# Prefetching the recurrence phase's weights during the graph-attention phase, with the DVE start-up order of both phases adjusted

A Trainium2 kernel in raw Bass, reviewed for correctness before it was run.

## The reference

~~~python
import numpy as np
import jax
import jax.numpy as jnp
def _softmax(x, axis=-1):
    return jax.nn.softmax(x, axis=axis)
def _gelu(x):
    return jax.nn.gelu(x, approximate=True)
def _silu(x):
    return jax.nn.silu(x)
def _sigmoid(x):
    return jax.nn.sigmoid(x)
def _layernorm(x, axis=-1, eps=1e-05):
    m = jnp.mean(x, axis=axis, keepdims=True)
    v = jnp.var(x, axis=axis, keepdims=True)
    return (x - m) / jnp.sqrt(v + eps)
def _scatter_add(tgt, idx, src, axis=0):
    return tgt.at[idx].add(src)
def _segment_sum(src, seg, n):
    return jax.ops.segment_sum(src, seg, n)
kernel_name = 'mk_adj_preln_d4_adj_r2_3ebd68'
def setup_inputs(seed: int=0):
    np.random.seed(seed)
    _w = jnp.asarray
    def _rec_inputs():
        import jax
        import jax.numpy as jnp
        _gk = jax.random.key(seed)
        x = -0.0002928 + 1 * jax.random.normal(jax.random.fold_in(_gk, 1), (128, 64, 256), jnp.float32)
        _a = jax.random.bernoulli(jax.random.fold_in(_gk, 2), 0.0625, (64, 64))
        _a = jnp.logical_or(_a, jnp.swapaxes(_a, -1, -2))
        _a = jnp.logical_or(_a, jnp.eye(64, dtype=bool))
        _af = _a.astype(jnp.float32)
        adj = _af
        return (x, adj)
    x, adj = _rec_inputs()
    def _L0_gnn_setup():
        import jax, jax.numpy as jnp
        import numpy as np
        B, N, D, H = (4, 1024, 256, 8)
        HD = D // H
        key = jax.random.key(seed)
        ks = jax.random.split(key, 10)
        x = jax.random.normal(ks[0], (B, N, D), dtype=jnp.float32)
        adj = (jax.random.uniform(ks[1], (N, N)) < 0.1).astype(jnp.float32)
        s = 1.0 / np.sqrt(D)
        Wq = jax.random.normal(ks[2], (D, D), dtype=jnp.float32) * s
        Wk = jax.random.normal(ks[3], (D, D), dtype=jnp.float32) * s
        Wv = jax.random.normal(ks[4], (D, D), dtype=jnp.float32) * s
        Wo = jax.random.normal(ks[5], (D, D), dtype=jnp.float32) * s
        bq = jnp.zeros((D,), jnp.float32)
        bk = jnp.zeros((D,), jnp.float32)
        bv = jnp.zeros((D,), jnp.float32)
        bo = jnp.zeros((D,), jnp.float32)
        return {'x': x, 'adj': adj, 'Wq': Wq, 'bq': bq, 'Wk': Wk, 'bk': bk, 'Wv': Wv, 'bv': bv, 'Wo': Wo, 'bo': bo}
    _L0_gnn_all = _L0_gnn_setup()
    _L0_gnn_in = {k: v for k, v in _L0_gnn_all.items() if k in ('Wq', 'bq', 'Wk', 'bk', 'Wv', 'bv', 'Wo', 'bo')}
    del _L0_gnn_all
    def _L1_gnn_setup():
        import jax, jax.numpy as jnp
        import numpy as np
        B, N, D, H = (16, 1025, 256, 8)
        LN_EPS = 1e-05
        def _make_mask(key, n):
            n_proto = n - 1
            adj = jax.random.bernoulli(key, 0.03, (n_proto, n_proto)).astype(jnp.float32)
            adj = jnp.clip(adj + adj.T + jnp.eye(n_proto, dtype=jnp.float32), 0.0, 1.0)
            mask = jnp.zeros((n, n), dtype=jnp.float32)
            mask = mask.at[0, :].set(1.0).at[:, 0].set(1.0)
            mask = mask.at[1:, 1:].set(adj)
            return mask
        key = jax.random.key(seed)
        ks = jax.random.split(key, 7)
        s = 1.0 / np.sqrt(D)
        return {'x': jax.random.normal(ks[0], (B, N, D), dtype=jnp.float32), 'w_qkv': jax.random.uniform(ks[1], (D, 3 * D), dtype=jnp.float32, minval=-s, maxval=s), 'w_proj': jax.random.uniform(ks[2], (D, D), dtype=jnp.float32, minval=-s, maxval=s), 'b_proj': jnp.zeros((D,), dtype=jnp.float32), 'ln_gamma': jnp.ones((D,), dtype=jnp.float32), 'ln_beta': jnp.zeros((D,), dtype=jnp.float32), 'attn_mask': _make_mask(ks[3], N)}
    _L1_gnn_all = _L1_gnn_setup()
    _L1_gnn_in = {k: v for k, v in _L1_gnn_all.items() if k in ('w_qkv', 'w_proj', 'b_proj', 'ln_gamma', 'ln_beta')}
    del _L1_gnn_all
    def _L2_gnn_setup():
        import jax, jax.numpy as jnp
        import numpy as np
        ALPHA = 0.2
        key = jax.random.key(seed)
        k0, k1, k2, k3 = jax.random.split(key, 4)
        B, N, C, F = (64, 512, 256, 256)
        x = jax.random.normal(k0, (B, N, C), dtype=jnp.float32)
        W = jax.random.normal(k1, (C, F), dtype=jnp.float32) * (1.414 / np.sqrt(C + F))
        a = jax.random.normal(k2, (2 * F, 1), dtype=jnp.float32) * (1.414 / np.sqrt(2 * F + 1))
        beta = jnp.ones((1,), dtype=jnp.float32)
        mask = (jax.random.uniform(k3, (N, N)) < 0.3).astype(jnp.float32)
        return {'x': x, 'W': W, 'a': a, 'beta': beta, 'mask': mask}
    _L2_gnn_all = _L2_gnn_setup()
    _L2_gnn_in = {k: v for k, v in _L2_gnn_all.items() if k in ('W', 'a', 'beta')}
    del _L2_gnn_all
    def _L3_gnn_setup():
        import jax, jax.numpy as jnp
        import numpy as np
        B, N, D, T = (64, 128, 256, 3)
        def _lin(v, W, b):
            return jnp.einsum('...i,oi->...o', v, W) + b
        key = jax.random.key(seed)
        ks = jax.random.split(key, 12)
        s2 = 1.0 / np.sqrt(2 * D)
        s1 = 1.0 / np.sqrt(D)
        return {'x': jax.random.normal(ks[0], (B, N, D), jnp.float32), 'in_mat': jax.random.uniform(ks[1], (N, N), jnp.float32) / N, 'out_mat': jax.random.uniform(ks[2], (N, N), jnp.float32) / N, 'w3_w': jax.random.normal(ks[3], (D, 2 * D), jnp.float32) * s2, 'w3_b': jnp.zeros((D,), jnp.float32), 'u3_w': jax.random.normal(ks[4], (D, D), jnp.float32) * s1, 'u3_b': jnp.zeros((D,), jnp.float32), 'w4_w': jax.random.normal(ks[5], (D, 2 * D), jnp.float32) * s2, 'w4_b': jnp.zeros((D,), jnp.float32), 'w5_w': jax.random.normal(ks[6], (D, 2 * D), jnp.float32) * s2, 'w5_b': jnp.zeros((D,), jnp.float32), 'u5_w': jax.random.normal(ks[7], (D, D), jnp.float32) * s1, 'u5_b': jnp.zeros((D,), jnp.float32)}
    _L3_gnn_all = _L3_gnn_setup()
    _L3_gnn_in = {k: v for k, v in _L3_gnn_all.items() if k in ('w3_w', 'w3_b', 'u3_w', 'u3_b', 'w4_w', 'w4_b', 'w5_w', 'w5_b', 'u5_w', 'u5_b')}
    del _L3_gnn_all
    return {'x': x, 'adj': adj, 'L0_gnn_Wq': _L0_gnn_in['Wq'], 'L0_gnn_bq': _L0_gnn_in['bq'], 'L0_gnn_Wk': _L0_gnn_in['Wk'], 'L0_gnn_bk': _L0_gnn_in['bk'], 'L0_gnn_Wv': _L0_gnn_in['Wv'], 'L0_gnn_bv': _L0_gnn_in['bv'], 'L0_gnn_Wo': _L0_gnn_in['Wo'], 'L0_gnn_bo': _L0_gnn_in['bo'], 'L1_gnn_w_qkv': _L1_gnn_in['w_qkv'], 'L1_gnn_w_proj': _L1_gnn_in['w_proj'], 'L1_gnn_b_proj': _L1_gnn_in['b_proj'], 'L1_gnn_ln_gamma': _L1_gnn_in['ln_gamma'], 'L1_gnn_ln_beta': _L1_gnn_in['ln_beta'], 'L2_gnn_W': _L2_gnn_in['W'], 'L2_gnn_a': _L2_gnn_in['a'], 'L2_gnn_beta': _L2_gnn_in['beta'], 'L3_gnn_w3_w': _L3_gnn_in['w3_w'], 'L3_gnn_w3_b': _L3_gnn_in['w3_b'], 'L3_gnn_u3_w': _L3_gnn_in['u3_w'], 'L3_gnn_u3_b': _L3_gnn_in['u3_b'], 'L3_gnn_w4_w': _L3_gnn_in['w4_w'], 'L3_gnn_w4_b': _L3_gnn_in['w4_b'], 'L3_gnn_w5_w': _L3_gnn_in['w5_w'], 'L3_gnn_w5_b': _L3_gnn_in['w5_b'], 'L3_gnn_u5_w': _L3_gnn_in['u5_w'], 'L3_gnn_u5_b': _L3_gnn_in['u5_b']}
def reference(x, adj, L0_gnn_Wq, L0_gnn_bq, L0_gnn_Wk, L0_gnn_bk, L0_gnn_Wv, L0_gnn_bv, L0_gnn_Wo, L0_gnn_bo, L1_gnn_w_qkv, L1_gnn_w_proj, L1_gnn_b_proj, L1_gnn_ln_gamma, L1_gnn_ln_beta, L2_gnn_W, L2_gnn_a, L2_gnn_beta, L3_gnn_w3_w, L3_gnn_w3_b, L3_gnn_u3_w, L3_gnn_u3_b, L3_gnn_w4_w, L3_gnn_w4_b, L3_gnn_w5_w, L3_gnn_w5_b, L3_gnn_u5_w, L3_gnn_u5_b):
    import jax
    import jax.numpy as jnp
    def _L0_gnn_ref(x, adj, Wq, bq, Wk, bk, Wv, bv, Wo, bo):
        import jax, jax.numpy as jnp
        import numpy as np
        B, N, D, H = (4, 1024, 256, 8)
        HD = D // H
        b, n, d = x.shape
        q = (x @ Wq + bq).reshape(b, n, H, HD)
        k = (x @ Wk + bk).reshape(b, n, H, HD)
        v = (x @ Wv + bv).reshape(b, n, H, HD)
        scores = jnp.einsum('bqhd,bkhd->bhqk', q, k) / jnp.sqrt(jnp.float32(HD))
        scores = scores + (1.0 - adj)[None, None, :, :] * -1000000000.0
        attn = jax.nn.softmax(scores, axis=-1)
        out = jnp.einsum('bhqk,bkhd->bqhd', attn, v).reshape(b, n, d)
        return out @ Wo + bo
    def _L1_gnn_ref(x, w_qkv, w_proj, b_proj, ln_gamma, ln_beta, attn_mask):
        import jax, jax.numpy as jnp
        import numpy as np
        B, N, D, H = (16, 1025, 256, 8)
        LN_EPS = 1e-05
        def _make_mask(key, n):
            n_proto = n - 1
            adj = jax.random.bernoulli(key, 0.03, (n_proto, n_proto)).astype(jnp.float32)
            adj = jnp.clip(adj + adj.T + jnp.eye(n_proto, dtype=jnp.float32), 0.0, 1.0)
            mask = jnp.zeros((n, n), dtype=jnp.float32)
            mask = mask.at[0, :].set(1.0).at[:, 0].set(1.0)
            mask = mask.at[1:, 1:].set(adj)
            return mask
        b, n, d = x.shape
        hd = d // H
        scale = hd ** (-0.5)
        qkv = (x @ w_qkv).reshape(b, n, 3, H, hd).transpose(2, 0, 3, 1, 4)
        q, k, v = (qkv[0], qkv[1], qkv[2])
        attn = jnp.einsum('bhnd,bhmd->bhnm', q, k) * scale
        attn = jnp.where(attn_mask[None, None] == 0, -jnp.inf, attn)
        attn = jax.nn.softmax(attn, axis=-1)
        o = jnp.einsum('bhnm,bhmd->bhnd', attn, v).transpose(0, 2, 1, 3).reshape(b, n, d)
        o = o @ w_proj + b_proj
        mu = jnp.mean(o, axis=-1, keepdims=True)
        var = jnp.mean(jnp.square(o - mu), axis=-1, keepdims=True)
        ln = (o - mu) * jax.lax.rsqrt(var + LN_EPS) * ln_gamma + ln_beta
        return o + ln
    def _L2_gnn_ref(x, W, a, beta, mask):
        import jax, jax.numpy as jnp
        import numpy as np
        ALPHA = 0.2
        F_ = W.shape[1]
        h = jnp.einsum('bnc,cf->bnf', x, W)
        a1, a2 = (a[:F_, 0], a[F_:, 0])
        s1 = jnp.einsum('bnf,f->bn', h, a1)
        s2 = jnp.einsum('bnf,f->bn', h, a2)
        e = jax.nn.leaky_relu(s1[:, :, None] + s2[:, None, :], negative_slope=ALPHA)
        e = e * mask[None, :, :]
        att = jax.nn.softmax(e, axis=2)
        h_prime = jnp.einsum('bij,bjf->bif', att, h)
        return jax.nn.elu(h_prime + beta * h)
    def _L3_gnn_ref(x, in_mat, out_mat, w3_w, w3_b, u3_w, u3_b, w4_w, w4_b, w5_w, w5_b, u5_w, u5_b):
        import jax, jax.numpy as jnp
        import numpy as np
        B, N, D, T = (64, 128, 256, 3)
        def _lin(v, W, b):
            return jnp.einsum('...i,oi->...o', v, W) + b
        h = x
        for _ in range(T):
            a_in = jnp.einsum('nm,bmd->bnd', in_mat, h)
            a_out = jnp.einsum('nm,bmd->bnd', out_mat, h)
            av = jnp.concatenate([a_in, a_out], axis=-1)
            z = jax.nn.sigmoid(_lin(av, w3_w, w3_b) + _lin(h, u3_w, u3_b))
            r = jax.nn.sigmoid(_lin(av, w4_w, w4_b) + _lin(h, u3_w, u3_b))
            hv = jnp.tanh(_lin(av, w5_w, w5_b) + _lin(r * h, u5_w, u5_b))
            h = (1.0 - z) * h + z * hv
        return h
    h = jnp.maximum(_layernorm(x, axis=-1), 0.0)
    x = x + _L0_gnn_ref(h, adj, L0_gnn_Wq, L0_gnn_bq, L0_gnn_Wk, L0_gnn_bk, L0_gnn_Wv, L0_gnn_bv, L0_gnn_Wo, L0_gnn_bo)
    h = jnp.maximum(_layernorm(x, axis=-1), 0.0)
    x = x + _L1_gnn_ref(h, L1_gnn_w_qkv, L1_gnn_w_proj, L1_gnn_b_proj, L1_gnn_ln_gamma, L1_gnn_ln_beta, adj)
    h = jnp.maximum(_layernorm(x, axis=-1), 0.0)
    x = x + _L2_gnn_ref(h, L2_gnn_W, L2_gnn_a, L2_gnn_beta, adj)
    h = jnp.maximum(_layernorm(x, axis=-1), 0.0)
    x = x + _L3_gnn_ref(h, adj, adj, L3_gnn_w3_w, L3_gnn_w3_b, L3_gnn_u3_w, L3_gnn_u3_b, L3_gnn_w4_w, L3_gnn_w4_b, L3_gnn_w5_w, L3_gnn_w5_b, L3_gnn_u5_w, L3_gnn_u5_b)
    return x
_drawn_inputs = setup_inputs
def setup_inputs(seed=0):
    import zlib
    import numpy as np
    out = dict(_drawn_inputs(seed))
    spreads = {'L0_gnn_bq': (0.0, 0.778),
     'L0_gnn_bk': (0.0, 0.8),
     'L0_gnn_bv': (0.0, 0.1),
     'L0_gnn_bo': (0.0, 0.1),
     'L1_gnn_b_proj': (0.0, 0.1),
     'L1_gnn_ln_gamma': (1.0, 0.2),
     'L1_gnn_ln_beta': (0.0, 0.1),
     'L3_gnn_w3_b': (0.0, 0.356),
     'L3_gnn_u3_b': (0.0, 0.447),
     'L3_gnn_w4_b': (0.0, 0.8),
     'L3_gnn_w5_b': (0.0, 0.278),
     'L3_gnn_u5_b': (0.0, 0.1)}
    factors = {'L2_gnn_a': 7.924}
    for name, (base, spread) in spreads.items():
        noise = np.random.default_rng([zlib.crc32(name.encode()), seed]).standard_normal(out[name].shape)
        drawn = base * np.exp(spread * noise) if base else spread * noise
        out[name] = jnp.asarray(drawn.astype(out[name].dtype))
    for name, factor in factors.items():
        out[name] = (out[name] * factor).astype(out[name].dtype)
    return out
~~~

## The kernel before

This version passed the check below.

Parts that the change does not touch are left out, as marked.

~~~python
import concourse.bass as bass
from concourse import mybir
from contextlib import ExitStack
import numpy as np
F32 = mybir.dt.float32
F32R = mybir.dt.float32r
ALU = mybir.AluOpType
ACT = mybir.ActivationFunctionType
AX = mybir.AxisListType
B, N, D = 128, 64, 256
HEADS = 8
HD = D // HEADS
P = 128
EPS = 1e-5
ALPHA = 0.2
TILES = B * N // P
CT = 4
CW = CT * P
CHUNKS = TILES // CT
FT = D // P
BANK = 512
STEPS = 3
MASKED = -3e38
# ... lines 24 to 32 left out
class Phase(ExitStack):
    def __init__(self, nc):
        super().__init__()
        self.handles = []
        self.callback(self.clear, nc)
    def semaphore(self, nc, name):
        self.handles.append(nc.alloc_semaphore(name))
# ... lines 40 to 45 left out
class Parts:
    def __init__(self, ctx, nc, name, shape):
        self.hi = ctx.enter_context(nc.sbuf_tensor(name + "_hi", shape, F32R))
        self.lo = ctx.enter_context(nc.sbuf_tensor(name + "_lo", shape, F32R))
def product(pe, out, stationary, moving, begins=True, ends=True):
    terms = []
    for s, m in zip(stationary, moving):
        terms += [(s[0], m[0]), (s[0], m[1]), (s[1], m[0])]
    for n, (s, m) in enumerate(terms):
        last = pe.matmul(out, s, m, start=(begins and n == 0),
                         stop=(ends and n == len(terms) - 1))
# ... lines 57 to 59 left out
def spread_rows(ap, times):
    return ap.rearrange("(a n) -> a n", a=1).to_broadcast([times, ap.shape[0]])
def load_columns(ap):
    return ap.rearrange("(f p) -> p f", p=P)
class LayerNorm:
    def __init__(self, nc, ctx, tag, x, ident, transposed=True):
        def sb(name, shape, dt=F32):
            return ctx.enter_context(nc.sbuf_tensor(f"{tag}_{name}", shape, dt))
        def sem(name):
            return ctx.semaphore(nc, f"{tag}_{name}")
        self.x, self.ident = x, ident
        self.stats = sb("stats", [P, CT, 6])
        self.mean_var = sb("mean_var", [P, CT, 2])
# ... lines 73 to 89 left out
    def dve_carry(self, dve, sem, count):
        dve.wait_ge(sem, count)
        dve.memset(self.carrier[:], 0.0)
    def dve_stats(self, dve, c):
        for t in range(CT):
            last = dve.bn_stats(self.stats[:, t, :], self.x[:, bass.ds(c * CT + t, 1), :])
# ... lines 96 to 104 left out
    def pool_rstd(self, pool, c):
# ... lines 106 to 109 left out
        pool.tensor_tensor(self.rstd[:], self.var_eps[:], self.minus_half[:], ALU.pow)\
            .then_inc(self.rstd_ready, 1)
    def dve_normalise(self, dve, c):
        dve.wait_ge(self.rstd_ready, c + 1)
        wait(dve, self.xT_ready, c * FT)
# ... lines 115 to 119 left out
    def pe_transpose(self, pe, c, f, bank):
        pe.wait_ge(self.xn_ready, c + 1)
        for t in range(CT):
            last = pe.transpose(bank[:, t * P:(t + 1) * P], self.xn[:, t, f * P:(f + 1) * P], self.ident[:])
        last.then_inc(self.xT_ready, 1)
    def act_high(self, act, c, f, bank):
# ... lines 126 to 131 left out
def attention_phase(nc, tag, x, ident, psum, w, first_load=None, tail_norm=None):
    scores, ring = psum
    R = P // HD
    SCALE = float(np.float32(1.0) / np.sqrt(np.float32(HD)))
    BEGIN = 3
    with Phase(nc) as ctx:
        def sb(name, shape, dt=F32):
            return ctx.enter_context(nc.sbuf_tensor(f"{tag}_{name}", shape, dt))
        def sem(name):
            return ctx.semaphore(nc, f"{tag}_{name}")
        ln = LayerNorm(nc, ctx, tag, x, ident)
        hT = ln.hT
        names = ["q", "k", "v", "o"]
        parts = {n: Parts(ctx, nc, f"{tag}_w{n}", [P, FT, D]) for n in names}
        stage = sb("stage", [P, len(names), FT, D])
        mask = sb("mask", [P, N])
# ... lines 148 to 160 left out
        if tail_norm:
# ... lines 162 to 168 left out
            beta = sb("beta", [P, D])
        w_loaded = [sem(f"w{n}_loaded") for n in names]
        small_loaded = sem("small_loaded")
        w_hi_ready = sem("w_hi_ready")
# ... lines 173 to 205 left out
        X_CUTS = [0, 1, 3, CHUNKS]
        small = [(adj2[0:N, :], w["adj"]), (adj2[N:P, :], w["adj"]), (out_bias[:], spread_rows(w["bo"], P))]
        if "bq" in w:
            small += [(col_bias[:, n, :], load_columns(w[b])) for n, b in enumerate(("bq", "bk", "bv"))]
        if tail_norm:
            small += [(gamma[:], spread_rows(tail_norm["gamma"], P)), (beta[:], spread_rows(tail_norm["beta"], P))]
# ... lines 212 to 219 left out
        with nc.Block() as block:
            @block.sync
            def _(sp):
                if first_load is not None:
                    xs = first_load.rearrange("b n d -> (b n) d").rearrange("(t p) d -> p t d", p=P)
                    sp.dma_start(x[:, 0:CT, :], xs[:, 0:CT, :]).then_inc(x_loaded[0], 16)
                for n, name in enumerate(names[:3]):
                    sp.dma_start(stage[:, n, :, :], w["w" + name]).then_inc(w_loaded[n], 16)
                for dst, src in small:
                    sp.dma_start(dst, src).then_inc(small_loaded, 16)
                sp.dma_start(stage[:, 3, :, :], w["wo"]).then_inc(w_loaded[3], 16)
                if first_load is not None:
                    for n in (1, 2):
                        a, b = X_CUTS[n] * CT, X_CUTS[n + 1] * CT
                        sp.dma_start(x[:, a:b, :], xs[:, a:b, :]).then_inc(x_loaded[n], 16)
            @block.gpsimd
            def _(pool):
# ... lines 237 to 296 left out
            def _(act):
                for n in range(len(names)):
                    act.wait_ge(w_loaded[n], 16)
                    act.activation(parts[names[n]].hi[:], stage[:, n, :, :], ACT.Copy).then_inc(w_hi_ready, 1)
                if "bq" in w:
# ... lines 302 to 315 left out
                def body(i, par):
# ... lines 317 to 341 left out
                    if exists(i + 1):
                        c = i + 1
                        for n, dst in enumerate((qT, kT)):
                            for m in range(FT):
                                act.wait_ge(qk_ready, c * 2 * FT + n * FT + m + 1)
# ... lines 347 to 354 left out
            def _(dve):
# ... lines 356 to 358 left out
                chunk_loaded(0)
                ln.dve_stats(dve, 0)
                for n in range(len(names)):
                    dve.wait_ge(w_hi_ready, n + 1)
                    dve.tensor_tensor(parts[names[n]].lo[:], stage[:, n, :, :], f32(parts[names[n]].hi[:]),
                                      ALU.subtract).then_inc(w_lo_ready, 1)
                    if n == 0:
                        ln.dve_normalise(dve, 0)
                        dve.wait_ge(small_loaded, 16 * len(small))
                        if w["fill"] == "additive":
# ... lines 369 to 379 left out
                def mask_and_max(i, par, r):
                    dve.wait_ge(s_ready, i * R + r + 1)
                    dve.scalar_tensor_tensor(
                        sr(par, r), scores[:, r, :].rearrange("p (a k) -> p a k", k=N), SCALE,
                        mask[:].unsqueeze(1).to_broadcast([P, CT * 2, N]),
                        ALU.mult, ALU.add).then_inc(s_masked, 1)
# ... lines 386 to 402 left out
                def body(i, par):
                    if isinstance(i, int) and i == -1:
                        for f in range(FT):
                            ln.dve_low(dve, 0, f, ring[:, f, :])
                        chunk_loaded(1)
                        ln.dve_stats(dve, 1)
                        ln.dve_normalise(dve, 1)
                        return
                    if isinstance(i, int) and i == 0 and first_load is not None:
# ... lines 412 to 443 left out
                    if exists(i + 2):
                        ln.dve_stats(dve, i + 2)
                    if exists(i):
                        sums(i, par, 0)
# ... lines 448 to 476 left out
                    if exists(i + 2):
                        ln.dve_normalise(dve, i + 2)
                iterations(dve, body, 3 if tail_norm else 2)
            @block.tensor
            def _(pe):
# ... lines 482 to 484 left out
                def scores_of(i, r):
                    rows = slice(r * HD, (r + 1) * HD)
                    for t in range(CT):
                        for m in range(2):
                            for g in range(2):
                                tok = slice(t * P + g * N, t * P + (g + 1) * N)
                                last = pe.matmul(
                                    scores[g * N:(g + 1) * N, r, (2 * t + m) * N:(2 * t + m + 1) * N],
                                    qT[rows, m, tok], kT[rows, m, tok], start=True, stop=True)
                    last.then_inc(s_ready, 1)
# ... lines 495 to 500 left out
                def body(i, par):
# ... lines 502 to 520 left out
                    if exists(i - 1):
                        c = i - 1
                        for r in range(R):
# ... lines 524 to 528 left out
                            for t in range(CT):
                                last = pe.transpose(
                                    ring[:, r, t * P:(t + 1) * P],
                                    s[:, 1 - par, r, t, :, :].rearrange("p m k -> p (m k)"), ident[:])
                            last.then_inc(pT_ready, 1)
                    if exists(i + 1):
# ... lines 535 to 547 left out
                                        last = pe.matmul(
                                            ring[r * HD:(r + 1) * HD, 2 + m, tok],
                                            v[rows, 1 - par, t, g, r * HD:(r + 1) * HD],
                                            pT[rows, r, t, g * N:(g + 1) * N], start=True, stop=True)
                            last.then_inc(oT_ready, 1)
                    if exists(i + 1):
                        c = i + 1
                        for n, name in enumerate(("q", "k")):
                            if isinstance(i, int) and i == -1:
                                pe.wait_ge(w_lo_ready, n + 1)
                            if n == 0:
                                pe.wait_ge(ln.hT_lo_ready, FT * (c + 1))
                            elif isinstance(i, int) and i == 0:
                                pe.wait_ge(v_copied, 2)
                            for m in range(FT):
                                if n == 1 and exists(i - 1):
                                    pe.wait_ge(oT_lo_ready, (i - 1) * FT + m + 1)
                                product(pe, ring[:, 2 * n + m, :], columns(parts[name], m), hT_moving)\
                                    .then_inc(qk_ready, 1)
                iterations(pe, body, 2)
def graph_attention_phase(nc, x, ident, psum, a):
    wide, ring = psum
    WX = D + 2
    with Phase(nc) as ctx:
        def sb(name, shape, dt=F32):
            return ctx.enter_context(nc.sbuf_tensor(f"l2_{name}", shape, dt))
        def sem(name):
            return ctx.semaphore(nc, f"l2_{name}")
        ln = LayerNorm(nc, ctx, "l2", x, ident)
        hT = ln.hT
        w_ext = sb("w_ext", [P, FT, WX])
        w = Parts(ctx, nc, "l2_w", [P, FT, WX])
        wa2 = Parts(ctx, nc, "l2_wa2", [P, FT, P])
        a_rows = sb("a_rows", [P, 2, D])
        wa_terms = sb("wa_terms", [P, 2, FT, D])
        adj2 = sb("adj2", [P, N])
        beta = sb("beta", [P, 1])
        hw = sb("hw", [P, 2, CT, WX])
        e = sb("e", [P, CT, N])
        e_lrelu = sb("e_lrelu", [P, CT, N])
        mx = sb("mx", [P, CT])
# ... lines 589 to 594 left out
        y_pos = sb("y_pos", [P, CT, D])
        w_loaded = sem("w_loaded")
        small_loaded = sem("small_loaded")
        wa_steps = sem("wa_steps")
# ... lines 599 to 620 left out
        x_done = sem("x_done")
        BEGIN = 3
        def iterations(eng, body):
            for i in range(-1, BEGIN):
                body(i, i % 2)
            with eng.Fori(0, (CHUNKS - 3 - BEGIN) // 2) as j:
                body(j * 2 + BEGIN, 1)
                body(j * 2 + BEGIN + 1, 0)
            for i in range(CHUNKS - 3, CHUNKS + 1):
                body(i, i % 2)
        with nc.Block() as block:
            @block.sync
            def _(sp):
                sp.dma_start(w_ext[:, :, 0:D], a["L2_gnn_W"].rearrange("(k p) n -> p k n", p=P)).then_inc(w_loaded, 16)
                for n in range(2):
                    row = a["L2_gnn_a"][n * D:(n + 1) * D, :].rearrange("n a -> (n a)")
                    sp.dma_start(a_rows[:, n, :], spread_rows(row, P)).then_inc(small_loaded, 16)
                for g in range(2):
                    sp.dma_start(adj2[g * N:(g + 1) * N, :], a["adj"]).then_inc(small_loaded, 16)
                sp.dma_start(beta[:], spread_rows(a["L2_gnn_beta"], P)).then_inc(small_loaded, 16)
            @block.gpsimd
            def _(pool):
                ln.pool_setup(pool)
                pool.memset(att[:], 0.0).then_inc(att_cleared, 1)
                pool.wait_ge(att_cleared, 1)
                def body(i, par):
                    if isinstance(i, int) and i == -1:
                        ln.pool_rstd(pool, 0)
                        ln.pool_rstd(pool, 1)
                        return
                    if exists(i):
                        pool.wait_ge(e_max, i + 1)
                        pool.tensor_tensor(e[:], e[:], mx[:].unsqueeze(2).to_broadcast([P, CT, N]),
                                           ALU.subtract).then_inc(e_shifted, 1)
                    if exists(i + 2):
                        ln.pool_rstd(pool, i + 2)
                    if exists(i - 1):
                        c = i - 1
                        pool.wait_ge(y_read, (c + 1) * 2)
                        xc = x[:, bass.ds(c * CT, CT), :]
                        pool.tensor_tensor(xc, xc, y_pos[:], ALU.add).then_inc(x_plus_pos, 1)
# ... lines 662 to 679 left out
                            act.wait_ge(agg_ready, c * 2 + g + 1)
                            y = wide[:, 2 + g, 0:2 * D].rearrange("p (t c) -> p t c", t=2)
                            tiles = slice(2 * g, 2 * g + 2)
                            act.activation(y_pos[:, tiles, :], y, ACT.Relu)
                            act.activation(y_neg[:, tiles, :], y, ACT.Relu, scale=-1.0).then_inc(y_read, 1)
                        act.wait_ge(y_read, (c + 1) * 2)
                        act.activation(y_neg[:], y_neg[:], ACT.Exp, scale=-1.0).then_inc(y_exp_ready, 1)
                    if exists(i + 1):
                        for t in (0, 1):
                            copy_hw(i + 1, 1 - par, t)
                    if exists(i):
                        act.wait_ge(e_shifted, i + 1)
                        act.activation(e[:], e[:], ACT.Exp).then_inc(e_exp, 1)
                    if exists(i + 1):
                        for t in (2, 3):
                            copy_hw(i + 1, 1 - par, t)
                iterations(act, body)
            @block.vector
            def _(dve):
                ln.dve_stats(dve, 0)
                dve.wait_ge(att_cleared, 1)
                ln.dve_normalise(dve, 0)
                dve.wait_ge(w_loaded, 16)
                dve.wait_ge(small_loaded, 16 * 5)
                for n in range(2):
                    last = dve.tensor_tensor(wa_terms[:, n, :, :], w_ext[:, :, 0:D],
                                             a_rows[:, n, :].unsqueeze(1).to_broadcast([P, FT, D]), ALU.mult)
                last.then_inc(wa_steps, 1)
                dve.wait_ge(wa_steps, 1)
                for n in range(2):
                    last = dve.reduce_sum(w_ext[:, :, D + n], wa_terms[:, n, :, :], AX.X)
                last.then_inc(wa_steps, 1)
                dve.wait_ge(w_hi_ready, 1)
                dve.tensor_tensor(w.lo[:], w_ext[:], f32(w.hi[:]), ALU.subtract).then_inc(w_lo_ready, 1)
                dve.wait_ge(w_hi_ready, 2)
                dve.tensor_tensor(wa2.lo[:], w_ext[:, :, D + 1:D + 2].to_broadcast([P, FT, P]), f32(wa2.hi[:]),
                                  ALU.subtract).then_inc(w_lo_ready, 1)
                dve.tensor_scalar(beta_ident[:], ident[:], beta[:, 0:1], None, ALU.mult).then_inc(beta_ident_ready, 1)
                dve.wait_ge(beta_ident_ready, 1)
                def body(i, par):
                    if exists(i + 1):
                        for f in range(FT):
                            ln.dve_low(dve, i + 1, f, ring[:, f, :])
                    if isinstance(i, int) and i == -1:
                        ln.dve_stats(dve, 1)
                        ln.dve_normalise(dve, 1)
                        return
                    if exists(i):
# ... lines 728 to 742 left out
                    if exists(i + 2):
                        ln.dve_stats(dve, i + 2)
                    if exists(i):
                        dve.wait_ge(e_exp, i + 1)
# ... lines 747 to 756 left out
                    if exists(i + 2):
                        ln.dve_normalise(dve, i + 2)
                    if exists(i):
                        wait(dve, agg_ready, i * 2)
# ... lines 761 to 772 left out
            def _(pe):
# ... lines 774 to 776 left out
                def body(i, par):
# ... lines 778 to 791 left out
                    if exists(i):
                        pe.wait_ge(att_ready, i + 1)
                        for t in range(CT):
                            last = pe.transpose(ring[:, 3, t * P:(t + 1) * P],
                                                att[:, t, :, :].rearrange("p g j -> p (g j)"), ident[:])
                        last.then_inc(attT_ready, 1)
                    if exists(i + 2):
                        for f in range(FT):
                            ln.pe_transpose(pe, i + 2, f, ring[:, f, :])
                    if exists(i):
                        if exists(i + 1):
                            pe.wait_ge(hw_copied, (i + 2) * CT)
                        else:
                            pe.wait_ge(y_read, i * 2)
                        pe.wait_ge(attT_copied, i + 1)
                        for g in range(2):
                            for t in (2 * g, 2 * g + 1):
                                last = pe.matmul(wide[:, 2 + g, (t % 2) * D:(t % 2 + 1) * D], attT[:, t, :],
                                                 hw[:, par, t, 0:D], start=True, stop=True)
                            last.then_inc(agg_ready, 1)
                iterations(pe, body)
def recurrence_phase(nc, x, ident, psum, a, out):
    bank_a, bank_b = psum
    ring, high = bank_b, bank_a
    GROUPS = CHUNKS // 2
    HALVES = 2 * STEPS
    with Phase(nc) as ctx:
        def sb(name, shape, dt=F32):
            return ctx.enter_context(nc.sbuf_tensor(f"l3_{name}", shape, dt))
        def sem(name):
            return ctx.semaphore(nc, f"l3_{name}")
        ln = LayerNorm(nc, ctx, "l3", x, ident, transposed=False)
        mats = ["w3", "w4", "w5", "u3", "u5"]
        wT = {m: Parts(ctx, nc, f"l3_{m}", [P, FT, D]) for m in mats}
        w_stage = sb("w_stage", [P, 3, FT, 2 * D])
        u_stage = sb("u_stage", [P, 2, FT, D])
        b_stage = sb("b_stage", [P, 5, FT])
        bias = sb("bias", [P, 3, FT])
        adjT = sb("adjT", [P, P])
        adj = Parts(ctx, nc, "l3_adj", [P, P])
        h0 = [sb(f"h0_{q}", [P, FT, CW]) for q in "ab"]
        h = [sb(f"h_{q}", [P, FT, CW]) for q in "ab"]
        hp = [Parts(ctx, nc, f"l3_hp_{q}", [P, FT, CW]) for q in "ab"]
        tok = Parts(ctx, nc, "l3_tok", [P, CT, D])
        agg = Parts(ctx, nc, "l3_agg", [P, FT, CW])
        hu = sb("hu", [P, FT, CW])
        r = sb("r", [P, FT, CW])
        z = sb("z", [P, FT, CW])
        hv = sb("hv", [P, FT, CW])
        rh = sb("rh", [P, FT, CW])
        rhp = Parts(ctx, nc, "l3_rhp", [P, FT, CW])
        adj_cleared = sem("adj_cleared")
        adj_loaded = sem("adj_loaded")
        w_loaded = sem("w_loaded")
        b_loaded = sem("b_loaded")
        halves_added = sem("halves_added")
        b_ready = sem("b_ready")
        wT_ready = sem("wT_ready")
        wT_hi_ready = sem("wT_hi_ready")
        wT_lo_ready = sem("wT_lo_ready")
        tok_ready = sem("tok_ready")
        tok_hi_ready = sem("tok_hi_ready")
        tok_lo_ready = sem("tok_lo_ready")
        hu_ready = sem("hu_ready")
        hu_copied = sem("hu_copied")
        agg_ready = sem("agg_ready")
        agg_hi_ready = sem("agg_hi_ready")
        agg_lo_ready = sem("agg_lo_ready")
        r_ready = sem("r_ready")
        r_added = sem("r_added")
        r_done = sem("r_done")
        z_ready = sem("z_ready")
        z_added = sem("z_added")
        z_done = sem("z_done")
        rh_done = sem("rh_done")
# ... lines 867 to 879 left out
        stored = sem("stored")
        class Half:
            def __init__(self, g, k):
                fixed = isinstance(g, int)
                self.n = g * HALVES + k
# ... lines 885 to 902 left out
                        self.leaves = group * 2 - 1
                if self.k == 0 and not self.first:
                    self.left = group * 2 - 2
                self.later = group * (HALVES - 2) + self.k
                self.before_step = STEPS - 1 if self.k == 0 else (self.k - 1) // 2
                self.before_later = self.later
            def h_me(self):
                return h0[self.me] if self.step == 0 else h[self.me]
            def h_before(self):
                return h0[self.other] if self.before_step == 0 else h[self.other]
        def halves(eng, body):
            body(Half(0, 0))
            with eng.Fori(0, GROUPS - 1) as g:
                for k in range(1, HALVES + 1):
                    body(Half(g, k))
            for k in range(1, HALVES + 1):
                body(Half(GROUPS - 1, k))
        with nc.Block() as block:
            @block.sync
            def _(sp):
                for n, m in enumerate(("w3", "w4", "w5")):
                    sp.dma_start(w_stage[:, n, :, :], a[f"L3_gnn_{m}_w"].rearrange("(o p) i -> p o i", p=P))\
                        .then_inc(w_loaded, 16)
                for n, m in enumerate(("u3", "u5")):
                    sp.dma_start(u_stage[:, n, :, :], a[f"L3_gnn_{m}_w"].rearrange("(o p) i -> p o i", p=P))\
                        .then_inc(w_loaded, 16)
                for n, m in enumerate(mats):
                    sp.dma_start(b_stage[:, n, :], load_columns(a[f"L3_gnn_{m}_b"])).then_inc(b_loaded, 16)
                sp.wait_ge(adj_cleared, 1)
                for g in range(2):
                    sp.dma_start(adjT[g * N:(g + 1) * N, g * N:(g + 1) * N], a["adj"].rearrange("i j -> j i"))\
                        .then_inc(adj_loaded, 16)
                dst = out.rearrange("b n d -> (b n) d").rearrange("(t p) d -> p t d", p=P)
                with sp.Fori(0, CHUNKS) as c:
                    sp.wait_ge(x_done, c * 2 + 2)
                    sp.dma_start(dst[:, bass.ds(c * CT, CT), :], x[:, bass.ds(c * CT, CT), :]).then_inc(stored, 16)
                sp.wait_ge(stored, 16 * CHUNKS)
            @block.gpsimd
            def _(pool):
                ln.pool_setup(pool)
                pool.memset(adjT[:], 0.0).then_inc(adj_cleared, 1)
                ln.pool_rstd(pool, 0)
                with pool.Fori(1, CHUNKS) as c:
                    ln.pool_rstd(pool, c)
            @block.scalar
            def _(act):
                for n, m in enumerate(mats):
                    act.wait_ge(wT_ready, n + 1)
                    bank = ring[:, n, :] if n < 4 else high[:, 0, :]
# ... lines 952 to 988 left out
                            act.wait_ge(hv_ready, (n - 1) * FT + m + 1)
                            act.activation(hv[:, m, :], high[:, 2 + m, :], ACT.Tanh, bias=bias[:, 2, m:m + 1])\
                                .then_inc(hv_done, 1)
                    if s.enters is not None:
                        enter(s.enters, s.other)
                    for m in range(FT):
                        if not s.first:
                            act.wait_ge(h_done, (n - 1) * FT + m + 1)
                            if s.before_step < STEPS - 1:
                                act.activation(hp[s.other].hi[:, m, :], h[s.other][:, m, :], ACT.Copy)\
                                    .then_inc(h_hi_ready, 1)
                    for m in range(FT):
                        if not s.last:
                            act.wait_ge(r_added, n * FT + m + 1)
                            act.activation(r[:, m, :], r[:, m, :], ACT.Sigmoid, bias=bias[:, 1, m:m + 1])\
                                .then_inc(r_done, 1)
                enter(0, 0)
                halves(act, body)
            @block.vector
            def _(dve):
                ln.dve_stats(dve, 0)
                dve.wait_ge(w_loaded, 16 * 5)
                dve.tensor_tensor(w_stage[:, :, :, 0:D], w_stage[:, :, :, 0:D], w_stage[:, :, :, D:2 * D], ALU.add)\
                    .then_inc(halves_added, 1)
                ln.dve_normalise(dve, 0)
                dve.wait_ge(b_loaded, 16 * 5)
                for n, (wb, ub) in enumerate(((0, 3), (1, 3), (2, 4))):
                    dve.tensor_tensor(bias[:, n, :], b_stage[:, wb, :], b_stage[:, ub, :], ALU.add).then_inc(b_ready, 1)
                for n, m in enumerate(mats):
                    dve.wait_ge(wT_hi_ready, n + 1)
                    bank = ring[:, n, :] if n < 4 else high[:, 0, :]
                    dve.tensor_tensor(wT[m].lo[:], bank.rearrange("p (k o) -> p k o", k=FT), f32(wT[m].hi[:]),
                                      ALU.subtract).then_inc(wT_lo_ready, 1)
                dve.wait_ge(wT_hi_ready, 6)
                dve.tensor_tensor(adj.lo[:], adjT[:], f32(adj.hi[:]), ALU.subtract).then_inc(wT_lo_ready, 1)
                def enter(c, me):
                    for f in range(FT):
                        dve.wait_ge(h0_hi_ready, c * FT + f + 1)
                        dve.scalar_tensor_tensor(hp[me].lo[:, f, :], ring[:, 2 + f, :], 0.0,
                                                 f32(hp[me].hi[:, f, :]), ALU.max, ALU.subtract)\
                            .then_inc(h0_lo_ready, 1)
                def leave(c):
                    for q in range(2):
                        dve.wait_ge(final_ready, c * 2 + q + 1)
                        xc = x[:, bass.ds(c * CT + 2 * q, 2), :]
                        dve.tensor_tensor(xc, xc, ring[:, 2 + q, :].rearrange("p (t d) -> p t d", t=2),
                                          ALU.add).then_inc(x_done, 1)
                def body(s):
# ... lines 1037 to 1057 left out
                    if s.k == 1 and not s.stops:
                        ln.dve_stats(dve, s.chunk + 1)
                    if s.k == 2 and not s.stops:
                        ln.dve_normalise(dve, s.chunk + 2)
                    if s.k == 3 and not s.stops:
                        ln.dve_stats(dve, s.chunk + 2)
                    if not s.first:
                        dve.wait_ge(z_done, n * FT)
# ... lines 1066 to 1085 left out
                    if s.k == 5 and s.enters is not None:
                        ln.dve_normalise(dve, s.chunk + 2)
                    if not s.last:
                        for m in range(FT):
# ... lines 1090 to 1093 left out
                enter(0, 0)
                ln.dve_stats(dve, 1)
                ln.dve_normalise(dve, 1)
                halves(dve, body)
            @block.tensor
            def _(pe):
# ... lines 1100 to 1106 left out
                pe.wait_ge(halves_added, 1)
                for n, m in enumerate(mats):
                    bank = ring[:, n, :] if n < 4 else high[:, 0, :]
                    for k in range(FT):
                        for o in range(FT):
                            src = w_stage[:, n, o, k * P:(k + 1) * P] if n < 3 else u_stage[:, n - 3, o, k * P:(k + 1) * P]
                            last = pe.transpose(bank[:, k * D + o * P:k * D + (o + 1) * P], src, ident[:])
                    last.then_inc(wT_ready, 1)
                pe.wait_ge(wT_lo_ready, 6)
                def body(s):
                    n = s.n
                    if not s.last:
# ... lines 1119 to 1124 left out
                        for q in range(2):
                            for t in (2 * q, 2 * q + 1):
                                for f in range(FT):
                                    at = (t % 2) * D + f * P
                                    last = pe.transpose(ring[:, q, at:at + P],
                                                        s.h_me()[:, f, t * P:(t + 1) * P], ident[:])
                            last.then_inc(tok_ready, 1)
                        if s.step == 0:
# ... lines 1133 to 1141 left out
                        for m in range(FT):
                            product(pe, ring[:, 2 + m, :], columns(wT["u3"], m), moving(hp[s.me])).then_inc(hu_ready, 1)
                        pe.wait_ge(tok_lo_ready, (n + 1) * 2)
                        if not s.first:
# ... lines 1146 to 1152 left out
                    if not s.first:
                        pe.wait_ge(rh_lo_ready, n)
                        for m in range(FT):
                            product(pe, high[:, 2 + m, :], columns(wT["u5"], m), moving(rhp), begins=False)\
                                .then_inc(hv_ready, 1)
                    if s.enters is not None:
                        pe.wait_ge(hu_copied, (n + 1) * FT)
                        enter(s.enters)
                    if not s.last:
                        pe.wait_ge(agg_lo_ready, (n + 1) * FT)
                        for m in range(FT):
                            product(pe, ring[:, m, :], columns(wT["w4"], m), moving(agg)).then_inc(r_ready, 1)
                        for m in range(FT):
                            product(pe, high[:, m, :], columns(wT["w3"], m), moving(agg)).then_inc(z_ready, 1)
                        if not s.first:
                            pe.wait_ge(hv_done, n * FT)
                        for m in range(FT):
                            product(pe, high[:, 2 + m, :], columns(wT["w5"], m), moving(agg), ends=False)
                    if s.leaves is not None:
                        pe.wait_ge(h_done, n * FT)
# ... lines 1173 to 1178 left out
                        for q in range(2):
                            for t in (2 * q, 2 * q + 1):
                                for f in range(FT):
                                    at = (t % 2) * D + f * P
                                    last = pe.transpose(ring[:, 2 + q, at:at + P],
                                                        h[s.other][:, f, t * P:(t + 1) * P], ident[:])
                            last.then_inc(final_ready, 1)
                enter(0)
                halves(pe, body)
def build(nc, a, out):
    with ExitStack() as ctx:
        x = ctx.enter_context(nc.sbuf_tensor("x", [P, TILES, D], F32))
        ident = ctx.enter_context(nc.sbuf_tensor("ident", [P, P], F32))
        scores = ctx.enter_context(nc.psum_tensor("scores", [P, 4, BANK], F32))
        ring = ctx.enter_context(nc.psum_tensor("ring", [P, 4, BANK], F32))
        ident_steps = ctx.enter_context(nc.semaphore("ident_steps"))
        ctx.enter_context(nc.allow_non_contiguous_dma(reason="small transposed and replicated loads"))
        with nc.Block() as block:
            @block.gpsimd
            def _(pool):
                pool.memset(ident[:], 0.0).then_inc(ident_steps, 1)
                pool.wait_ge(ident_steps, 1)
                pool.affine_select(out=ident[:], in_=ident[:], compare_op=ALU.not_equal, fill=1.0, base=0,
                                   pattern=[[-1, P]], channel_multiplier=1).then_inc(ident_steps, 1)
                pool.wait_ge(ident_steps, 2)
        def rows(ap):
            return ap.rearrange("(k p) n -> p k n", p=P)
        adj = a["adj"]
        attention_phase(nc, "l0", x, ident, (scores, ring), dict(
            adj=adj, wq=rows(a["L0_gnn_Wq"]), wk=rows(a["L0_gnn_Wk"]), wv=rows(a["L0_gnn_Wv"]),
            wo=rows(a["L0_gnn_Wo"]), bq=a["L0_gnn_bq"], bk=a["L0_gnn_bk"], bv=a["L0_gnn_bv"],
            bo=a["L0_gnn_bo"], fill="additive"), first_load=a["x"])
        wqkv = rows(a["L1_gnn_w_qkv"])
        attention_phase(nc, "l1", x, ident, (scores, ring), dict(
            adj=adj, wq=wqkv[:, :, 0:D], wk=wqkv[:, :, D:2 * D], wv=wqkv[:, :, 2 * D:3 * D],
            wo=rows(a["L1_gnn_w_proj"]), bo=a["L1_gnn_b_proj"], fill="exclusive"),
            tail_norm=dict(gamma=a["L1_gnn_ln_gamma"], beta=a["L1_gnn_ln_beta"]))
        graph_attention_phase(nc, x, ident, (scores, ring), a)
        recurrence_phase(nc, x, ident, (scores, ring), a, out)
INPUTS = ["x", "adj", "L0_gnn_Wq", "L0_gnn_bq", "L0_gnn_Wk", "L0_gnn_bk", "L0_gnn_Wv", "L0_gnn_bv",
          "L0_gnn_Wo", "L0_gnn_bo", "L1_gnn_w_qkv", "L1_gnn_w_proj", "L1_gnn_b_proj", "L1_gnn_ln_gamma",
          "L1_gnn_ln_beta", "L2_gnn_W", "L2_gnn_a", "L2_gnn_beta", "L3_gnn_w3_w", "L3_gnn_w3_b",
          "L3_gnn_u3_w", "L3_gnn_u3_b", "L3_gnn_w4_w", "L3_gnn_w4_b", "L3_gnn_w5_w", "L3_gnn_w5_b",
          "L3_gnn_u5_w", "L3_gnn_u5_b"]
def kernel(**inputs):
    import numpy as np
    import concourse.bacc as bacc
    from concourse import mybir as mb
    from concourse.bass_utils import run_bass_kernel_spmd as run
    nc = bacc.Bacc("TRN2", target_bir_lowering=False, num_devices=1)
    arrays, handles = {}, {}
    for name in INPUTS:
        v = np.ascontiguousarray(inputs[name])
        arrays[f"in_{name}"] = v
        handles[name] = nc.dram_tensor(f"in_{name}", v.shape, mb.dt.from_np(v.dtype), kind="ExternalInput").ap()
    out = nc.dram_tensor("out_x", (B, N, D), mb.dt.float32, kind="ExternalOutput").ap()
    build(nc, handles, out)
    result = run(nc, [arrays], core_ids=[0])
    return result.results[0]["out_x"]
~~~

## The change

The recurrence phase used to begin by loading its three wide weight matrices, two square ones and five bias vectors, and its first transposes had to wait for those loads. The new class `RecurrenceWeights` owns the staging tensors and their two semaphores outside both phases, and the graph-attention phase's sync queue issues the loads after its own. The data is then on chip when the recurrence phase starts, so the vector engine adds the weight halves first and the tensor engine can begin its transposes sooner. In the graph-attention phase the first normalisation also moves ahead of the wait for the cleared `att` tile, which it does not use.

~~~diff
--- before.py
+++ after.py
@@ -564,9 +564,9 @@
                                     pe.wait_ge(oT_lo_ready, (i - 1) * FT + m + 1)
                                 product(pe, ring[:, 2 * n + m, :], columns(parts[name], m), hT_moving)\
                                     .then_inc(qk_ready, 1)
                 iterations(pe, body, 2)
-def graph_attention_phase(nc, x, ident, psum, a):
+def graph_attention_phase(nc, x, ident, psum, a, next_weights):
     wide, ring = psum
     WX = D + 2
     with Phase(nc) as ctx:
         def sb(name, shape, dt=F32):
@@ -637,8 +637,9 @@
                     sp.dma_start(a_rows[:, n, :], spread_rows(row, P)).then_inc(small_loaded, 16)
                 for g in range(2):
                     sp.dma_start(adj2[g * N:(g + 1) * N, :], a["adj"]).then_inc(small_loaded, 16)
                 sp.dma_start(beta[:], spread_rows(a["L2_gnn_beta"], P)).then_inc(small_loaded, 16)
+                next_weights.load(sp)
             @block.gpsimd
             def _(pool):
                 ln.pool_setup(pool)
                 pool.memset(att[:], 0.0).then_inc(att_cleared, 1)
@@ -696,10 +697,10 @@
                 iterations(act, body)
             @block.vector
             def _(dve):
                 ln.dve_stats(dve, 0)
+                ln.dve_normalise(dve, 0)
                 dve.wait_ge(att_cleared, 1)
-                ln.dve_normalise(dve, 0)
                 dve.wait_ge(w_loaded, 16)
                 dve.wait_ge(small_loaded, 16 * 5)
                 for n in range(2):
                     last = dve.tensor_tensor(wa_terms[:, n, :, :], w_ext[:, :, 0:D],
@@ -809,9 +810,26 @@
                                 last = pe.matmul(wide[:, 2 + g, (t % 2) * D:(t % 2 + 1) * D], attT[:, t, :],
                                                  hw[:, par, t, 0:D], start=True, stop=True)
                             last.then_inc(agg_ready, 1)
                 iterations(pe, body)
-def recurrence_phase(nc, x, ident, psum, a, out):
+class RecurrenceWeights:
+    def __init__(self, nc, ctx, a):
+        self.w = ctx.enter_context(nc.sbuf_tensor("l3_w_stage", [P, 3, FT, 2 * D], F32))
+        self.u = ctx.enter_context(nc.sbuf_tensor("l3_u_stage", [P, 2, FT, D], F32))
+        self.b = ctx.enter_context(nc.sbuf_tensor("l3_b_stage", [P, 5, FT], F32))
+        self.w_loaded = ctx.enter_context(nc.semaphore("l3_w_loaded"))
+        self.b_loaded = ctx.enter_context(nc.semaphore("l3_b_loaded"))
+        self.a = a
+    def load(self, sp):
+        for n, m in enumerate(("w3", "w4", "w5")):
+            sp.dma_start(self.w[:, n, :, :], self.a[f"L3_gnn_{m}_w"].rearrange("(o p) i -> p o i", p=P))\
+                .then_inc(self.w_loaded, 16)
+        for n, m in enumerate(("u3", "u5")):
+            sp.dma_start(self.u[:, n, :, :], self.a[f"L3_gnn_{m}_w"].rearrange("(o p) i -> p o i", p=P))\
+                .then_inc(self.w_loaded, 16)
+        for n, m in enumerate(("w3", "w4", "w5", "u3", "u5")):
+            sp.dma_start(self.b[:, n, :], load_columns(self.a[f"L3_gnn_{m}_b"])).then_inc(self.b_loaded, 16)
+def recurrence_phase(nc, x, ident, psum, a, weights, out):
     bank_a, bank_b = psum
     ring, high = bank_b, bank_a
     GROUPS = CHUNKS // 2
     HALVES = 2 * STEPS
@@ -822,11 +840,9 @@
             return ctx.semaphore(nc, f"l3_{name}")
         ln = LayerNorm(nc, ctx, "l3", x, ident, transposed=False)
         mats = ["w3", "w4", "w5", "u3", "u5"]
         wT = {m: Parts(ctx, nc, f"l3_{m}", [P, FT, D]) for m in mats}
-        w_stage = sb("w_stage", [P, 3, FT, 2 * D])
-        u_stage = sb("u_stage", [P, 2, FT, D])
-        b_stage = sb("b_stage", [P, 5, FT])
+        w_stage, u_stage, b_stage = weights.w, weights.u, weights.b
         bias = sb("bias", [P, 3, FT])
         adjT = sb("adjT", [P, P])
         adj = Parts(ctx, nc, "l3_adj", [P, P])
         h0 = [sb(f"h0_{q}", [P, FT, CW]) for q in "ab"]
@@ -841,10 +857,9 @@
         rh = sb("rh", [P, FT, CW])
         rhp = Parts(ctx, nc, "l3_rhp", [P, FT, CW])
         adj_cleared = sem("adj_cleared")
         adj_loaded = sem("adj_loaded")
-        w_loaded = sem("w_loaded")
-        b_loaded = sem("b_loaded")
+        w_loaded, b_loaded = weights.w_loaded, weights.b_loaded
         halves_added = sem("halves_added")
         b_ready = sem("b_ready")
         wT_ready = sem("wT_ready")
         wT_hi_ready = sem("wT_hi_ready")
@@ -919,16 +934,8 @@
                 body(Half(GROUPS - 1, k))
         with nc.Block() as block:
             @block.sync
             def _(sp):
-                for n, m in enumerate(("w3", "w4", "w5")):
-                    sp.dma_start(w_stage[:, n, :, :], a[f"L3_gnn_{m}_w"].rearrange("(o p) i -> p o i", p=P))\
-                        .then_inc(w_loaded, 16)
-                for n, m in enumerate(("u3", "u5")):
-                    sp.dma_start(u_stage[:, n, :, :], a[f"L3_gnn_{m}_w"].rearrange("(o p) i -> p o i", p=P))\
-                        .then_inc(w_loaded, 16)
-                for n, m in enumerate(mats):
-                    sp.dma_start(b_stage[:, n, :], load_columns(a[f"L3_gnn_{m}_b"])).then_inc(b_loaded, 16)
                 sp.wait_ge(adj_cleared, 1)
                 for g in range(2):
                     sp.dma_start(adjT[g * N:(g + 1) * N, g * N:(g + 1) * N], a["adj"].rearrange("i j -> j i"))\
                         .then_inc(adj_loaded, 16)
@@ -1005,12 +1012,12 @@
                 enter(0, 0)
                 halves(act, body)
             @block.vector
             def _(dve):
-                ln.dve_stats(dve, 0)
                 dve.wait_ge(w_loaded, 16 * 5)
                 dve.tensor_tensor(w_stage[:, :, :, 0:D], w_stage[:, :, :, 0:D], w_stage[:, :, :, D:2 * D], ALU.add)\
                     .then_inc(halves_added, 1)
+                ln.dve_stats(dve, 0)
                 ln.dve_normalise(dve, 0)
                 dve.wait_ge(b_loaded, 16 * 5)
                 for n, (wb, ub) in enumerate(((0, 3), (1, 3), (2, 4))):
                     dve.tensor_tensor(bias[:, n, :], b_stage[:, wb, :], b_stage[:, ub, :], ALU.add).then_inc(b_ready, 1)
@@ -1212,10 +1219,11 @@
         attention_phase(nc, "l1", x, ident, (scores, ring), dict(
             adj=adj, wq=wqkv[:, :, 0:D], wk=wqkv[:, :, D:2 * D], wv=wqkv[:, :, 2 * D:3 * D],
             wo=rows(a["L1_gnn_w_proj"]), bo=a["L1_gnn_b_proj"], fill="exclusive"),
             tail_norm=dict(gamma=a["L1_gnn_ln_gamma"], beta=a["L1_gnn_ln_beta"]))
-        graph_attention_phase(nc, x, ident, (scores, ring), a)
-        recurrence_phase(nc, x, ident, (scores, ring), a, out)
+        weights = RecurrenceWeights(nc, ctx, a)
+        graph_attention_phase(nc, x, ident, (scores, ring), a, weights)
+        recurrence_phase(nc, x, ident, (scores, ring), a, weights, out)
 INPUTS = ["x", "adj", "L0_gnn_Wq", "L0_gnn_bq", "L0_gnn_Wk", "L0_gnn_bk", "L0_gnn_Wv", "L0_gnn_bv",
           "L0_gnn_Wo", "L0_gnn_bo", "L1_gnn_w_qkv", "L1_gnn_w_proj", "L1_gnn_b_proj", "L1_gnn_ln_gamma",
           "L1_gnn_ln_beta", "L2_gnn_W", "L2_gnn_a", "L2_gnn_beta", "L3_gnn_w3_w", "L3_gnn_w3_b",
           "L3_gnn_u3_w", "L3_gnn_u3_b", "L3_gnn_w4_w", "L3_gnn_w4_b", "L3_gnn_w5_w", "L3_gnn_w5_b",
~~~

## The check

The check is the build for the chip, then a run in the instruction-level simulator with its race detector on. The run must end, and the outputs must be finite and agree with the reference within bounds. The ways it can end:

A. it passes
B. a data race: two accesses to the same memory (SBUF, PSUM or DRAM) that nothing orders, a PSUM bank conflict among them
C. a semaphore race: a wait that different increments can meet, or an increment or clear that is not ordered with a wait and can change what the wait sees
D. deadlock or hang: instructions wait on each other for ever, whether the build finds the cycle, the simulator stops, or the run times out
E. NaN or inf turns up in an output or on the way
F. wrong values: finite, but they differ from the reference by more than the check allows
G. a read of memory that was never written or still holds another tile's data, or an access out of bounds
H. the build refuses the kernel: no space, an operand or instruction that the hardware rules do not allow, or a check of the builder such as low-precision accumulation
I. the chip stops the program with an error

## The review, before the run

**Staging buffers that outlive a block (least trusted).** `l3_w_stage`, `l3_u_stage` and `l3_b_stage` are entered on the outer `ctx` of `build`, after the l1 phase has closed and before the l2 phase opens. They sit below both later phases in the allocation stack and are released after both, so no l2 or l3 tensor can share their bytes.

The bytes did belong to l1 tensors. The l2 block starts only after the l1 block ends, and the old l2 code already relied on that boundary when it loaded `w_ext` over former l1 memory.

The ten DMAs are not waited on inside l2, so the block boundary does not order their data. The readers do:
- DVE runs `dve.wait_ge(w_loaded, 16 * 5)` before adding the halves.
- DVE runs `dve.wait_ge(b_loaded, 16 * 5)` before the bias adds.
- PE reads `w_stage` and `u_stage` only after `pe.wait_ge(halves_added, 1)`, which follows DVE's wait for all five weight loads.

**Semaphore counts.** `w_loaded` gets 3 + 2 DMAs of 16, which is 80, and the wait is for 80. `b_loaded` gets 5 × 16 = 80, and the wait is for 80. No partial count is used, so completion order among the DMAs does not matter. The Trainium skill's DMA page says that only the full increment shows the data has landed.

**Semaphore clearing.** `Phase` clears the handles appended by its own `semaphore` method. The two new ones come from `nc.semaphore`, as `ident_steps` does, so they are not in l2's list and should survive its exit. The body of `clear` is not shown. If it cleared a whole span of numbers instead of the listed handles, `w_loaded` could be zeroed and DVE would hang in l3. Nothing visible suggests that. Their own release comes after the l3 block, by which time DVE has seen all 80 counts on each.

**l2 DVE order.** `ln.dve_normalise(dve, 0)` now precedes `dve.wait_ge(att_cleared, 1)`. It needs `rstd_ready >= 1`. Pool reaches `pool_rstd(pool, 0)` after its setup, the `att` memset and its own `att_cleared` wait, none of which needs DVE beyond `dve_stats(0)`. There is no cycle. The `att_cleared` wait still precedes the body, where DVE first handles `att`.

**Statistics to normalisation on one engine.** Both phases now run stats and normalise back to back. The read of `mean_var` is ordered through Pool: `pool_rstd` consumes the statistics and increments `rstd_ready`, which normalise awaits. The old code already ran the pair adjacently for chunk 1 in several phases.

**l3 DVE order.** The add of halves precedes `dve_stats(0)`. It touches only `w_stage`, and its loads were queued in the previous block. Pool's `rstd(0)` waits a little longer but depends on nothing later. PE, ACT and DVE proceed through `wT_ready`, `wT_hi_ready` and `wT_lo_ready` as before.

**Sync queue.** l2 issues its own six loads first, so its `w_loaded` (16) and `small_loaded` (80) are unaffected. In l3 the queue begins at `sp.wait_ge(adj_cleared, 1)`, which Pool provides without needing sync.

**Space.** Staging takes 12,288 + 4,096 + 40 bytes per partition. With `x` at 64 KiB and roughly 49 KiB of l2 tensors, l2 stays near 130 KiB. l3 holds the same tensors as before, about 182 KiB. Both are below the roughly 208 KiB usable.

**Names, shapes and dtypes.** The old l3 declarations of the five names are removed, so none is duplicated. `(256, 512)` rearranged as `(o p) i -> p o i` gives `[128, 2, 512]`, matching `self.w[:, n, :, :]`. The square and bias loads are copied verbatim. The order w3, w4, w5, u3, u5 equals `mats`. Dtypes and arithmetic are unchanged, so the results should be too.

Chances: A 0.89, B 0.03, C 0.03, D 0.02, E 0.003, F 0.007, G 0.01, H 0.01, I 0.00.

Forecast: A.

## The result

The version passed the check.

## Which parts matter

Each of these was run through the same check:

- the change without its part at lines 923 to 1009 (from `for n, m in enumerate(("w3", "w4", "w5")):`) of the kernel before: failed with a data race ("RaceCondition: Single-core race (core 0) / WRITE(l3_w_stage) without proper synchronization with prior op WRITE(l3_w_stage) that updates l3_w_loaded to 16, but this WRITE only waited on l3_w_loaded >= 0 since its last clear or decrement (32 increments before that are not counted). Both are SDMA packets (numbered per (queue, engine) ring, over the whole run, in the order their producers registered them): prior is packets on HWDGE queue of SP (qSPDynamicHW) engines 0,1,2,3,4,5,6,7,8,9,10,11,12,13,14,15 (#28 on engine 0); current is packets on HWDGE queue o")

## Why

**The loads are in one place.** `next_weights.load(sp)` issues ten DMAs at the end of the sync queue in `graph_attention_phase`. The same change deletes the ten loads that stood at the head of the sync queue in `recurrence_phase`. That deletion is not tidying.

The run without the part at lines 923 to 1009 kept the old loads beside the new ones and failed. It reported "WRITE(l3_w_stage) without proper synchronization with prior op WRITE(l3_w_stage) that updates l3_w_loaded to 16". Two SP transfers wrote the same bytes, and the later one "only waited on l3_w_loaded >= 0".

The two sets of loads stood in different blocks, on the same SP queue. The detector accepted neither as order between them. By count, that part also spans the first `ln.dve_stats(dve, 0)` in l3, so the variant would have run those statistics twice. The message, as far as it is printed, names no tensor but `l3_w_stage`.

**The readers wait on semaphores.** The ten DMAs may be in flight when l2 ends. DVE runs `dve.wait_ge(w_loaded, 16 * 5)`, and the loads give 3 × 16 + 2 × 16 = 80. It runs `dve.wait_ge(b_loaded, 16 * 5)` against 5 × 16 = 80. PE's transposes follow `pe.wait_ge(halves_added, 1)`, which DVE gives after the 80. A lower threshold would let a reader start while a load was still landing. That slip was not run.

**Lifetime of the buffers.** `RecurrenceWeights(nc, ctx, a)` is entered on `build`'s own `ctx`, before the l2 phase opens. The three tensors stay allocated through l2 and l3. Had they been entered on l2's `Phase`, their bytes would be free for l3 tensors while a load might still be landing, and l3 would read released memory. Not run.

**Lifetime of the counts.** `w_loaded` and `b_loaded` come from `nc.semaphore`, as `ident_steps` does, so they are not appended to a phase's `handles`. Had they been made with l2's `sem`, the exit of l2 would presumably clear them before l3 waits. The body of `clear` is left out above. The passing run shows that the waits for 80 were met. The slip itself was not run.

**The DVE moves.** In l2, `ln.dve_normalise(dve, 0)` needs `rstd_ready` at 1. Pool gets there after its setup and the `att` memset. The one wait printed on that way is on its own `att_cleared`; most of `pool_rstd`, which takes DVE's statistics, and all of `pool_setup` are left out above. DVE's statistics come first. DVE's own `att_cleared` wait still precedes the body. In l3, the add of the halves touches only `w_stage`, and `dve_stats(0)` still precedes its normalise.

**Not settled.** No run leaves out the DVE moves alone, or the separate ownership of tensors and semaphores. For those places the evidence is the passing run and the code.

## On a chip

The pass does not show whether the prefetch saves time on a chip, because no timing is shown. The landing of the prefetched data should carry over: the Trainium skill's page "DMA: Bandwidth & Descriptors" holds that data has landed only at the full increment, and both waits ask for the full 80.

## The review in hindsight

The forecast was right. The step that decided it was the review's remark that "the block boundary does not order their data", followed by naming the readers that do wait and counting 80 against 80 on each semaphore. The run with the old loads kept bears that remark out, since the detector found no order between the two sets of writes in two blocks.

The review noted that the old l3 declarations were gone, to rule out duplicate names, and that l3's sync queue now "begins at `sp.wait_ge(adj_cleared, 1)`". It checked that line only for who provides the semaphore. It did not say that removing the old loads is itself needed to avoid a race on `l3_w_stage`, which is the one dependence the evidence shows directly.

Its doubt about `clear` was fairly marked as resting on a body not shown.

## What to carry to other kernels

When a load is moved into an earlier phase, check that the old load is gone: the run here that kept both failed with a write-write race, although both sets went out on the SP queue and stood in different blocks. Do not count a block boundary or a shared queue as order between writes to the same bytes by SP DMAs that nobody has waited on; find each reader's wait and check that it asks for the full sum of increments.
